# A change to a kernel

A Trainium2 kernel in Tile for eight cores. Each change is traced through the code before it is run; then its result is given, and at the end why.

## The inputs

From the reference program:

~~~python
kernel_name = 'mk_sandwich_d1_jaxref_r4_25b501'
~~~

The reference program's inputs, by name, type and shape, before any split over the cores:

~~~text
L0_attn_hidden_states: bfloat16 [16, 512, 256]
L0_attn_Wq: bfloat16 [256, 256]
L0_attn_bq: bfloat16 [256]
L0_attn_Wk: bfloat16 [256, 256]
L0_attn_bk: bfloat16 [256]
L0_attn_Wv: bfloat16 [256, 256]
L0_attn_bv: bfloat16 [256]
L0_ffn_ln_gamma: bfloat16 [256]
L0_ffn_ln_beta: bfloat16 [256]
L0_ffn_abel_w: bfloat16 [256, 256]
L0_ffn_abel_b: bfloat16 [256]
L0_ffn_moe_gate_w: bfloat16 [256, 8]
L0_ffn_moe_gate_b: bfloat16 [8]
L0_ffn_ew1: bfloat16 [8, 256, 512]
L0_ffn_eb1: bfloat16 [8, 512]
L0_ffn_ew2: bfloat16 [8, 512, 256]
L0_ffn_eb2: bfloat16 [8, 256]
L0_ffn_gens: bfloat16 [3, 256, 256]
L0_ffn_gc_w: bfloat16 [512, 1]
L0_ffn_gc_b: bfloat16 [1]
~~~

## The kernel

This version passes the check below. Parts that the changes do not touch are left out, as marked.

~~~python
import heapq
from contextlib import ExitStack
import concourse.bass as bass
import concourse.tile as tile
from concourse import mybir
BF = mybir.dt.bfloat16
F32 = mybir.dt.float32
F32R = mybir.dt.float32r
I32 = mybir.dt.int32
A = mybir.ActivationFunctionType
OP = mybir.AluOpType
PSUM = bass.MemoryType.PSUM
X = mybir.AxisListType.X
EPS = 1e-5
NSQ = 3
NT = 15
CORES = [list(range(8))]
def input_shard_spec():
    return {"L0_attn_hidden_states": (("core_a", "core_b", "hbm"), None, None)}
S177 = 177.0 ** 0.5
X3 = 2.0 / 3
X1 = X3 * (1 + S177) / 88
# ... lines 23 to 28 left out
PIECES = (((0, 0, 512, 0),),
          ((1, 0, 320, 192), (3, 0, 128, 64), (3, 320, 384, 0)),
          ((2, 192, 384, 0), (2, 0, 128, 192), (3, 384, 512, 320), (2, 384, 448, 448)))
PV = (((0, 0, 0, (0,)), (1, 2, 0, (0,)), (2, 4, 0, (0,)), (3, 6, 0, (0,))),
      ((0, 3, 0, (1,)), (1, 5, 0, (1,)), (2, 7, 1, (1, 1)), (0, 1, 0, (3,)), (2, 0, 2, (3, 0))),
      ((0, 3, 0, (2,)), (1, 0, 2, (2, 0)), (2, 1, 0, (2,)), (3, 7, 1, (2, 1)), (3, 5, 0, (3,))))
VZ = {(1, 1): 0, (2, 0): 1, (2, 1): 2, (3, 0): 3}
def kernel(tc, ins, outs):
    with ExitStack() as st:
        v = build(tc, ins, outs, st)
        with ExitStack() as fs:
            flag = ffn(v, fs, True)
        with tc.If(flag > 0):
            with ExitStack() as fs:
                ffn(v, fs, False)
def build(tc, ins, outs, st):
    nc = tc.nc
    W = {k[3:]: v for k, v in ins.items()}
# ... lines 47 to 49 left out
    cp = st.enter_context(tc.tile_pool(name="const", bufs=1))
    wp = st.enter_context(tc.tile_pool(name="work", bufs=2))
    xs = cp.tile([128, 2, 4, 256], BF, name="xs")
    wraw = cp.tile([128, 3, 2, 256], BF, name="wraw")
    def load_x(b, eng):
        eng.dma_start(out=xs[:, b, 1:4, :], in_=x[b, 64:448, :].rearrange("(t p) d -> p t d", p=128))
    def load_x0(b, eng):
        eng.dma_start(out=xs[0:64, b, 0, :], in_=x[b, 448:512, :])
        eng.dma_start(out=xs[64:128, b, 0, :], in_=x[b, 0:64, :])
    def load_w(i, n, eng):
        eng.dma_start(out=wraw[:, i], in_=W[n].rearrange("(o p) d -> p o d", p=128))
# ... lines 61 to 65 left out
    vec = cp.tile([48, 128], BF, name="vec")
# ... lines 67 to 69 left out
    bvb = cp.tile([128, 256], BF, name="bvb")
# ... lines 71 to 75 left out
    gens = cp.tile([128, 2, 256], BF, name="gens")
# ... lines 77 to 81 left out
    abw = cp.tile([128, 2, 264], BF, name="abw")
    nc.sync.dma_start(out=abw[:, :, 0:256], in_=W["ffn_abel_w"].rearrange("(k p) d -> p k d", p=128))
    nc.sync.dma_start(out=abw[:, :, 256:264], in_=W["ffn_moe_gate_w"].rearrange("(k p) d -> p k d", p=128))
    rowb = cp.tile([128, 264], BF, name="rowb")
# ... lines 86 to 88 left out
    gcb = cp.tile([128, 256], BF, name="gcb")
    nc.sync.dma_start(out=gcb[:], in_=W["ffn_gc_w"].rearrange("d o -> o d")[:, 0:256].broadcast_to([128, 256]))
    gcbias = cp.tile([128, 1], BF, name="gcbias")
    nc.sync.dma_start(out=gcbias[:], in_=W["ffn_gc_b"].rearrange("(o d) -> o d", o=1).broadcast_to([128, 1]))
    eb2 = cp.tile([8, 256], BF, name="eb2")
    nc.sync.dma_start(out=eb2[:], in_=W["ffn_eb2"][:, :])
    w1 = cp.tile([128, 8, 2, 512], BF, name="w1")
    w2 = cp.tile([128, 8, 4, 256], BF, name="w2")
# ... lines 97 to 100 left out
    zs = nc.dram_tensor("moe_zs", [NT * 128, 256], BF)
    ys = nc.dram_tensor("moe_ys", [NT * 128, 256], F32)
    ident = cp.tile([128, 128], BF, name="ident")
# ... lines 104 to 106 left out
    onesr = cp.tile([1, 128], BF, name="onesr")
    dve.memset(onesr[:], 1.0)
    dz = cp.tile([128, 512], BF, name="dz")
    dve.memset(dz[:], 0.0)
    epst = cp.tile([128, 1], F32, name="epst")
# ... lines 112 to 115 left out
    apl = ps.enter_context(tc.tile_pool(name="apl", bufs=1))
    scp = ps.enter_context(tc.tile_pool(name="scp", bufs=3, space=PSUM))
    ctp = ps.enter_context(tc.tile_pool(name="ctp", bufs=1, space=PSUM))
    gnp = ps.enter_context(tc.tile_pool(name="gnp", bufs=1, space=PSUM))
    gb = lambda n: gnp.tile([128, 512], F32, name=n, tag="genb")
    gbh = lambda n: gnp.tile([128, 1024], BF, name=n, tag="genb")
    sct = lambda n: scp.tile([128, 2, 512], F32, name=n, tag="sc")
    ctref = [ctp.tile([128, 512], F32, name="ct", tag="ct")]
    def warm(n, cols=512):
        p = sct("warm")
        for _ in range(n):
            pe.matmul(p[:, 0, 0:cols], lhsT=dz[:, 0:128], rhs=dz[:, 0:cols], start=True, stop=True)
    def warm_ct(n):
        for _ in range(n):
            pe.matmul(ctref[0][:, 272:512], lhsT=dz[:, 0:128], rhs=dz[:, 0:240], start=False, stop=True, skip_group_check=True)
    wT = apl.tile([128, 3, 2, 256], BF, name="wT")
    NP = 4
    pbuf = [apl.tile([128, 19, 64], BF, name=f"pbuf{i}") for i in range(NP)]
    va = [apl.tile([128, 4, 16, 17], BF, name=f"va{b}") for b in range(2)]
    vz = [apl.tile([128, 4, 16, 17], BF, name=f"vz{b}") for b in range(2)]
    qT = [apl.tile([128, 2, 2, 512], BF, name=f"qT{b}") for b in range(2)]
    kT = [apl.tile([128, 2, 512], BF, name=f"kT{b}") for b in range(2)]
    xn = [apl.tile([128, 4, 256], BF, name=f"xn{b}") for b in range(2)]
    xnT = [apl.tile([128, 2, 512], BF, name=f"xnT{b}") for b in range(2)]
    iota8 = cp.tile([128, 8], F32, name="iota8")
    base8 = cp.tile([128, 8], F32, name="base8")
    ones8 = cp.tile([128, 8], F32, name="ones8")
    off8 = cp.tile([128, 8], F32, name="off8")
    thr = cp.tile([128, 3], F32, name="thr")
    tri = cp.tile([128, 128], BF, name="tri")
    onesq = cp.tile([128, 128], BF, name="onesq")
    ebase = cp.tile([128, 4], F32, name="ebase")
    neghalf = cp.tile([128, 4], F32, name="neghalf")
    pool.memset(neghalf[:], -0.5)
    identx = cp.tile([128, 128], F32, name="identx")
    identf = cp.tile([128, 128], F32R, name="identf")
    qmask = cp.tile([128, 2], F32, name="qmask")
    pi = cp.tile([128, 2], mybir.dt.int32, name="pi")
# ... lines 154 to 156 left out
    def pool_setup(b):
        if b == 0:
            for t in pbuf:
                pool.memset(t[:, 0, :], 0.0)
                pool.memset(t[:, 1:19, :].rearrange("p (s c) w -> p s c w", s=2)[:, :, 8, :], 0.0)
        pool.memset(va[b][:, :, :, 16:17], 1.0)
        pool.memset(vz[b][:], 0.0)
# ... lines 164 to 179 left out
    def prow(dst, var):
        tv = wp.tile([128, 4], F32, name="rs_e")
        pool.tensor_scalar(tv[:], var, EPS, None, op0=OP.add)
        pool.tensor_tensor(dst, tv[:], neghalf[:], op=OP.pow)
    def stats(src, n, name):
        bn = wp.tile([128, 4, 6], F32, name="bn")
        mv = wp.tile([128, 4, 2], F32, name="mv_" + name)
        for t in range(n):
            dve.bn_stats(bn[:, t, :], src(t))
        for t in range(n):
            dve.bn_aggr(mv[:, t, :], bn[:, t, :])
        return mv
    def w_transposes(i, tp):
        for k in range(2):
            for o in range(2):
                pe.transpose(tp[:, (k * 2 + o) * 128:(k * 2 + o + 1) * 128], wraw[:, i, o, k * 128:(k + 1) * 128], ident[:])
    vecT = cp.tile([128, 48], F32, name="vecT")
    vecb = cp.tile([128, 2], F32, name="vecb")
# ... lines 198 to 200 left out
    def xn_apply(b, t, mv, r, eng):
        eng.tensor_scalar(xn[b][:, t, :], xs[:, b, t, :], mv[:, t, 0:1], r[:, t:t + 1], op0=OP.subtract, op1=OP.mult)
    def q_evac(b, m, par, c0, n, p):
        dve.tensor_scalar(qT[b][:, par, m, c0:c0 + n], p, vecb[:, m:m + 1], qmask[:, par:par + 1], op0=OP.add, op1=OP.mult)
    def qk_mm(b, m, i, c0, n, p):
        for k in range(2):
            pe.matmul(p, lhsT=wT[:, i, k, m * 128:(m + 1) * 128], rhs=xnT[b][:, k, c0:c0 + n], start=(k == 0), stop=(k == 1))
    def bg_qk(b, m):
        p = gb("k_ps")
        qk_mm(b, m, 1, 0, 512, p[:])
        dve.tensor_copy(kT[b][:, m, :], p[:])
        yield
        p = gb("q_ps")
        qk_mm(b, m, 0, 0, 512, p[:])
        q = wp.tile([128, 512], BF, name="qtmp")
        dve.tensor_scalar(q[:], p[:], vecb[:, m:m + 1], None, op0=OP.add)
        for par in range(2):
            dve.tensor_scalar(qT[b][:, par, m, :], q[:], qmask[:, par:par + 1], None, op0=OP.mult)
    def v_part(b, tt, p):
        for u in range(2):
            t = 2 * tt + u
            for k in range(2):
                pe.matmul(p[:, u * 256:u * 256 + 256], lhsT=xnT[b][:, k, t * 128:(t + 1) * 128], rhs=wT[:, 2, k, :],
                          start=(k == 0), stop=(k == 1))
        dve.tensor_tensor(va[b][:, 2 * tt:2 * tt + 2, :, 0:16], p.rearrange("p (t h d) -> p t h d", t=2, d=16),
                          bvb[:].rearrange("p (h d) -> p h d", d=16).unsqueeze(1).broadcast_to([128, 2, 16, 16]), op=OP.add)
        for (t, up), i in VZ.items():
            if t // 2 == tt:
                lo = 64 * up
                pool.tensor_copy(vz[b][lo:lo + 64, i], va[b][lo:lo + 64, t])
    def bg_v(b):
        for tt in range(2):
            v_part(b, tt, gb("v_ps")[:])
            yield
    ctxn = [cp.tile([128, 4, 256], F32, name=f"ctxn{b}") for b in range(2)]
    rec = [cp.tile([128, 4, 4, 4], F32, name=f"rec{b}") for b in range(2)]
# ... lines 237 to 257 left out
    def expo(u):
        act.activation(u["pb"][:, 1:19, :].rearrange("p (s c) w -> p s (c w)", s=2)[:, :, 0:512],
                       u["sc"][:], A.Exp, scale=0.25)
    def pv(u):
        b, m, par, pb = u["b"], u["m"], u["par"], u["pb"]
        if u["first"]:
            ctref[0] = ctp.tile([128, 512], F32, name="ct", tag="ct")
# ... lines 265 to 277 left out
    x2 = [cp.tile([128, 4, 256], F32, name=f"x2_{b}") for b in range(2)]
    zT = [cp.tile([128, 2, 512], BF, name=f"zT{b}") for b in range(2)]
    sc1 = [cp.tile([128, 4, 2], F32, name=f"sc1_{b}") for b in range(2)]
    WT = [cp.tile([8, 512], BF, name=f"WT{b}") for b in range(2)]
    Wd = [cp.tile([128, 4, 8], F32, name=f"Wd{b}") for b in range(2)]
    def mid(b, gb, gbh, routed):
        split = False
        mv = stats(lambda t: ctxn[b][:, t, :], 4, "ln2")
        r = wp.tile([128, 4], F32, name="r_ln2")
        prow(r[:], mv[:, :, 1])
        yield 3.4
        for t in range(4):
            if split and t > 1:
                pool.tensor_scalar(x2[b][:, t, :], ctxn[b][:, t, :], r[:, t:t + 1], None, op0=OP.mult)
                pool.tensor_tensor(x2[b][:, t, :], x2[b][:, t, :], xs[:, b, t, :], op=OP.add)
            else:
                dve.scalar_tensor_tensor(x2[b][:, t, :], ctxn[b][:, t, :], r[:, t:t + 1], xs[:, b, t, :],
                                         op0=OP.mult, op1=OP.add)
        dve.scalar_tensor_tensor(sc1[b][:, :, 1], mv[:, :, 0], -1.0, r[:], op0=OP.mult, op1=OP.mult)
        yield 2.8 if split else 1.5
        mv2 = stats(lambda t: x2[b][:, t, :], 4, "ln3")
        r2 = wp.tile([128, 4], F32, name="r2")
        v2 = wp.tile([128, 4], F32, name="v2")
# ... lines 301 to 303 left out
        z = wp.tile([128, 4, 256], BF, name="z")
        for t in range(4):
            (pool if split and t > 1 else dve).tensor_scalar(z[:, t, :], x2[b][:, t, :], mv2[:, t, 0:1], r2[:, t:t + 1],
                                                             op0=OP.subtract, op1=OP.mult)
        prow(sc1[b][:, :, 0], mv2[:, :, 1])
        yield 2.8 if split else 1.6
        tp = gbh("ztp")
        for k in range(2):
            for t in range(4):
# ... lines 313 to 315 left out
        yield 2.0
        lg = gb("lg")
        for t in range(4):
            o = lg[:, t * 8:t * 8 + 8]
            for k in range(2):
                pe.matmul(o, lhsT=zT[b][:, k, t * 128:(t + 1) * 128], rhs=abw[:, k, 256:264], start=(k == 0), stop=False)
            pe.matmul(o, lhsT=onesq[:], rhs=rowb[:, 256:264], start=False, stop=True)
        L = wp.tile([128, 4, 8], F32, name="L")
        dve.tensor_copy(L[:], lg[:, 0:32].rearrange("p (t e) -> p t e", e=8))
        mx = wp.tile([128, 4, 8], F32, name="mx")
        mi = wp.tile([128, 4, 8], mybir.dt.uint32, name="mi")
# ... lines 327 to 330 left out
        d = wp.tile([128, 4], F32, name="dd")
        dve.tensor_tensor(d[:], mx[:, :, 1], mx[:, :, 0], op=OP.subtract)
        dve.tensor_scalar(d[:], d[:], -80.0, None, op0=OP.max)
        dx = wp.tile([128, 4], F32, name="dx")
        pool.tensor_tensor(dx[:], ebase[:], d[:], op=OP.pow)
        ww = wp.tile([128, 4, 2], F32, name="ww")
        s = wp.tile([128, 4], F32, name="ds")
        pool.tensor_scalar(s[:], dx[:], 1.0, None, op0=OP.add)
        idf = wp.tile([128, 4, 2], F32, name="idf")
        dve.tensor_copy(idf[:], mi[:, :, 0:2])
        oh = wp.tile([128, 4, 2, 8], F32, name="oh")
        ohw = wp.tile([128, 4, 2, 8], F32, name="ohw")
        dve.tensor_tensor(oh[:], idf[:].unsqueeze(3).broadcast_to([128, 4, 2, 8]),
                          iota8[:].unsqueeze(1).unsqueeze(1).broadcast_to([128, 4, 2, 8]), op=OP.is_equal)
        if routed:
            yield from route(z, oh, gb)
        else:
            yield 4
        dve.reciprocal(ww[:, :, 0], s[:])
# ... lines 350 to 353 left out
        if routed:
            dve.tensor_copy(w0[:], ww[:])
    def w_transpose(b, gbh):
        wt_ps = gbh("wt_ps")
        for t in range(4):
            pe.transpose(wt_ps[0:8, t * 128:(t + 1) * 128], Wb[b][:, t, :], ident[:])
        dve.tensor_copy(WT[b][:], wt_ps[0:8, 0:512])
    Wb = [cp.tile([128, 4, 8], BF, name=f"Wb{b}") for b in range(2)]
    w0 = cp.tile([128, 4, 2], F32, name="w0")
    slot = cp.tile([128, 4, 2], I32, name="slot")
    ovexp = cp.tile([1, 8], I32, name="ovexp")
    zg = cp.tile([128, NT - 4, 256], BF, name="zg")
    onehot = cp.tile([128, 4, 4, 128], BF, name="onehot")
    iota128 = cp.tile([128, 128], BF, name="iota128")
    ztok = []
    zgT = cp.tile([128, 2, (NT + 1) * 128], BF, name="zgT")
    def route(z, oh, gb):
        M = wp.tile([128, 4, 8], BF, name="M")
# ... lines 372 to 381 left out
        r3 = rk[:, 0:32].rearrange("p (t e) -> p t e", e=8)
        bc = lambda a: a[:].unsqueeze(1).broadcast_to([128, 4, 8])
        gt = wp.tile([128, 8, 3], F32, name="gt")
        dve.tensor_tensor(gt[:], rk[:, 32:40].unsqueeze(2).broadcast_to([128, 8, 3]),
                          thr[:].unsqueeze(1).broadcast_to([128, 8, 3]), op=OP.is_gt)
        rb = wp.tile([128, 4, 8], F32, name="rb")
        ov = wp.tile([128, 8], F32, name="ov")
        dve.tensor_reduce(ov[:], gt[:], axis=X, op=OP.add)
        dve.tensor_tensor(rb[:], r3, bc(base8), op=OP.add)
        end = wp.tile([128, 8], F32, name="end")
        dve.tensor_tensor_scan(end[:], ones8[:], ov[:], 0.0, op0=OP.mult, op1=OP.add)
        dl = wp.tile([128, 8], F32, name="dl")
        dve.tensor_tensor(dl[:], end[:], ov[:], op=OP.subtract)
        dve.scalar_tensor_tensor(dl[:], dl[:], 128.0, off8[:], op0=OP.mult, op1=OP.add)
        pos = wp.tile([128, 4, 8], F32, name="pos")
        dve.scalar_tensor_tensor(pos[:], r3, 128.0, bc(dl), op0=OP.is_ge, op1=OP.mult)
        dve.tensor_tensor(pos[:], pos[:], rb[:], op=OP.add)
        ps_ = wp.tile([128, 4, 2, 8], F32, name="ps_")
        dve.tensor_tensor(ps_[:], oh[:], pos[:].unsqueeze(2).broadcast_to([128, 4, 2, 8]), op=OP.mult)
        sf = wp.tile([128, 4, 2], F32, name="sf")
# ... lines 402 to 404 left out
        for k in range(2):
            for t in range(4):
                i = pool.indirect_dma_start(out=zs[:, :], out_offset=bass.IndirectOffsetOnAxis(ap=slot[:, t, k:k + 1], axis=0),
                                            in_=z[:, t, :], in_offset=None)
                for q in prev:
                    tc.declare_no_dep(i.ins, q, reason="each token and choice has its own row")
                prev.append(i.ins.name)
        zv = zs[:, :].rearrange("(s p) d -> p s d", p=128)
# ... lines 413 to 415 left out
        rr = wp.tile([128, 4, 4], F32, name="rr")
        dve.scalar_tensor_tensor(rr[:], M[:, :, 0:4], -1000.0, r3[:, :, 0:4], op0=OP.mult, op1=OP.add)
        dve.tensor_scalar(rr[:], rr[:], 1000.0, None, op0=OP.add)
        cmp = wp.tile([1, 8, 8], F32, name="cmp")
        dve.tensor_tensor(cmp[:], end[0:1, :].unsqueeze(1).broadcast_to([1, 8, 8]),
                          iota8[0:1, :].unsqueeze(2).broadcast_to([1, 8, 8]), op=OP.is_le)
        oe = wp.tile([1, 8], F32, name="oe")
# ... lines 423 to 430 left out
    def gathered0(gb, i, eng):
        p = gb("zg0")
        for k in range(2):
            for t in range(4):
                pe.matmul(p[:, k * 256:k * 256 + 256], lhsT=ztok[0][:, t, k * 128:(k + 1) * 128],
                          rhs=onehot[:, t, 2 * i:2 * i + 2, :].rearrange("p e s -> p (e s)"), start=(t == 0), stop=(t == 3))
        for k in range(2):
            dst = zgT[:, k, 256 * i:256 * i + 256]
            if eng[k] is dve:
                dve.tensor_scalar(dst, p[:, k * 256:k * 256 + 256], gam(k), bet(k), op0=OP.mult, op1=OP.add)
            else:
                act.activation(dst, p[:, k * 256:k * 256 + 256], A.Identity, scale=gam(k), bias=bet(k))
    def gathered(gbh):
        for g in range(1, 4):
            n = min(4, NT - 4 * g)
            tp = gbh("zgtp")
            for k in range(2):
                for s in range(n):
                    pe.transpose(tp[:, k * 512 + s * 128:k * 512 + (s + 1) * 128], zg[:, 4 * g - 4 + s, k * 128:(k + 1) * 128], ident[:])
            dve.tensor_scalar(zgT[:, 0, g * 512:g * 512 + n * 128], tp[:, 0:n * 128], gam(0), bet(0), op0=OP.mult, op1=OP.add)
            act.activation(zgT[:, 1, g * 512:g * 512 + n * 128], tp[:, 512:512 + n * 128], A.Identity, scale=gam(1), bias=bet(1))
            yield 1.5
    Rx = cp.tile([128, 2, 264], BF, name="Rx")
    ex_all = cp.tile([128, 8, 260], F32R, name="ex_all")
    mine = cp.tile([128, 260], F32R, name="mine")
    chk = cp.tile([128, 4], F32, name="chk")
    onesf = cp.tile([128, 2], F32R, name="onesf")
    epl = ps.enter_context(tc.tile_pool(name="epl", bufs=1))
    et = lambda n: epl.tile([128, 512], F32R, name=n)
    k_ = lambda t: t.rearrange("p (k c) -> p k c", k=2)
    def prod(gb, lT, r):
        p = gb("ex_ps")
        lk = k_(lT) if len(lT.shape) == 2 else lT
        for m in range(2):
            for k in range(2):
                pe.matmul(p[:, m * 256:(m + 1) * 256], lhsT=lk[:, k, m * 128:(m + 1) * 128], rhs=k_(r)[:, k, :],
                          start=(k == 0), stop=(k == 1))
        return p[:]
    def check_sums(b):
        g = wp.tile([128, 64], F32, name="chk_t")
        r = rec[b][:].rearrange("p a c d -> p (a c d)")
        dve.tensor_scalar(g[:], r, 2.0 ** -80, None, op0=OP.is_ge)
        dve.scalar_tensor_tensor(g[:], r, 2.0 ** 60, g[:], op0=OP.is_le, op1=OP.mult, accum_out=chk[:, b:b + 1])
    def expm_local(NSQ, gb, gbh, et):
# ... lines 475 to 478 left out
        pool.tensor_scalar(xB[:], g2d, X1 * 2.0 ** -NSQ, None, op0=OP.mult)
        tp = gbh("gtp")
        for k in range(2):
            for o in range(2):
# ... lines 483 to 509 left out
        F, FT = [A2, xB], [A2T, U]
# ... lines 511 to 526 left out
        R = FT[NSQ % 2]
        for k in range(2):
            blk = R[:, k * 256 + k * 128:k * 256 + k * 128 + 128]
            dve.tensor_tensor(blk, blk, ident[:], op=OP.add)
        half = act.snap((act.partition_id() // 3) % 2, min_val=0, max_val=1)
        act.activation(mine[:, 0:256].unsqueeze(1), R[:].rearrange("p (k c) -> p k c", k=2)[:, bass.ds(half, 1), :], A.Copy)
        act.activation(mine[:, 256:260], chk[:], A.Copy)
        yield
        with tc.collective(replica_groups=CORES, shared_outs=[ex_all[:]], sems=1) as cc:
# ... lines 536 to 538 left out
    def expm_join(gb, et, fast):
        ET = lambda g: ex_all[:, g:g + 4:3, 0:256]
# ... lines 541 to 552 left out
        for g in (2, 1, 0):
# ... lines 554 to 558 left out
            if g:
                v = wp.tile([128, 4], F32R, name=f"jv{g}")
                dve.tensor_copy(v[:], p[:, 0:4])
            else:
                pv_ = p[:, 0:4].rearrange("p (k a) -> p k a", a=2)[:, :, 0:1]
                dve.tensor_copy(Rx[:, :, 256:257], pv_)
                dve.tensor_tensor(Rx[:, :, 257:258], pv_, Rx[:, :, 256:257], op=OP.subtract)
            yield
            if g:
                p = prod(gb, ET(g - 1), E2[:] if g == 2 else G[:])
                if g == 2:
                    dve.tensor_copy(G[:], p)
                else:
                    dve.tensor_copy(Rx[:, :, 0:256], k_(p))
                yield
    hgb = cp.tile([128, 1], F32, name="hgb")
    pool.tensor_scalar(hgb[:], gcbias[:], 0.5, None, op0=OP.mult)
    gcf = cp.tile([128, 4], F32R, name="gcf")
    bad = cp.tile([2, 1], I32, name="bad")
    def judge(gb):
# ... lines 579 to 581 left out
        n = cp.tile([2, 8, 2], F32, name="judge_n")
        q = cp.tile([2, 8, 1], F32, name="judge_q")
        s = cp.tile([2, 2], F32, name="judge_s")
# ... lines 585 to 593 left out
    man = ExitStack()
    man.enter_context(tc.manual_schedule(engines={mybir.EngineType.PE, mybir.EngineType.Activation, mybir.EngineType.DVE}))
    mv = stats(lambda t: xs[:, 0, (t + 1) % 4, :], 4, "ln1")
    rt = wp.tile([128, 4], F32, name="rs_t")
    r = wp.tile([128, 4], F32, name="r_ln1")
    act.activation(rt[:], mv[:, :, 1], A.Ln, bias=epst[:])
    act.activation(r[:], rt[:], A.Exp, scale=-0.5)
    def w_t(i):
        p = sct("wt")[:, 0, 0:256].bitcast(BF)
        w_transposes(i, p)
        act.activation(wT[:, i].rearrange("p k d -> p (k d)"), p, A.Copy)
    warm(9)
    w_t(0)
# ... lines 607 to 609 left out
    for i, t in enumerate((1, 2, 3, 0)):
        dve.tensor_scalar(xn[0][:, t, :], xs[:, 0, t, :], mv[:, i, 0:1], r[:, i:i + 1], op0=OP.subtract, op1=OP.mult)
        for k in range(2):
            pe.transpose(tpv[:, k, t * 128:(t + 1) * 128], xn[0][:, t, k * 128:(k + 1) * 128], ident[:])
    vt = gbh("vt")
    pe.transpose(vt[:, 0:8], vec[0:8, :], ident[0:8, 0:8])
    dve.tensor_copy(xnT[0][:, 0, :], tpv[:, 0, :])
    act.activation(xnT[0][:, 1, :], tpv[:, 1, :], A.Copy)
    dve.tensor_copy(vecb[:], vt[:, 4:6])
    w_t(2)
    pq = sct("qk0")
    qk_mm(0, 0, 1, 0, 512, pq[:, 0, :])
    act.activation(kT[0][:, 0, :], pq[:, 0, :], A.Copy)
    qk_mm(0, 0, 0, 0, 512, pq[:, 1, :])
    for par in range(2):
        q_evac(0, 0, par, 0, 512, pq[:, 1, :])
    wg = gb("warm")
    for _ in range(4):
        pe.matmul(wg[:], lhsT=dz[:, 0:128], rhs=dz[:], start=True, stop=True)
    scores(units[0:2])
    def bg_front1():
        mv = stats(lambda t: xs[:, 1, t, :], 4, "ln1")
        r = wp.tile([128, 4], F32, name="r_ln1")
        prow(r[:], mv[:, :, 1])
# ... lines 634 to 636 left out
        yield 3
        tp = gbh("tp")
        for k in range(2):
            for t in range(4):
# ... lines 641 to 643 left out
    seq = [0]
    now = [0]
    def task(t, gap, gen):
        heapq.heappush(heap, (t, seq[0], gap, gen))
        seq[0] += 1
    def fill(until):
        n = 0
        while heap and heap[0][0] < until:
            t, _, gap, gen = heapq.heappop(heap)
            now[0] = t
            d = next(gen, "end")
            if d != "end":
                n += 1
                task(t + (d or gap), gap, gen)
        return n
    NS = len(units) // 2
    ex, mid0 = expm_local(NSQ, gb, gbh, et), mid(0, gb, gbh, True)
    fr, qk01, qk10, v1, qk11 = bg_front1(), bg_qk(0, 1), bg_qk(1, 0), bg_v(1), bg_qk(1, 1)
    v0 = bg_v(0)
# ... lines 663 to 667 left out
    for p in range(NS + 1):
# ... lines 669 to 671 left out
        if p:
            pv(units[2 * p - 2])
            pv(units[2 * p - 1])
            if p in (13, NS):
                check_sums(p // NS)
        for i, g in enumerate(plan.get(p, (None, None))):
            if g is not None:
                next(g, None)
            if i:
                warm_ct(nwarm.get(p, 1))
            if i == 0 and p + 1 < NS:
                scores(units[2 * p + 2:2 * p + 4])
    for g in (fr, qk01, qk10, v0, v1, qk11):
        for _ in g:
            pass
    act.preload_act_table_set("gelu_and_others")
    next(ex)
    man.close()
    ps.close()
    return locals()
def attend_guarded(v, b, gb, gbh):
    tc, nc, dve, act, pe, pool = (v[n] for n in ("tc", "nc", "dve", "act", "pe", "pool"))
    xs, wraw, vecT, bvb, ident, ctxn = (v[n] for n in ("xs", "wraw", "vecT", "bvb", "ident", "ctxn"))
    with tc.tile_pool(name="gp", bufs=2) as sp:
        mask = sp.tile([128, 4, 512], BF, name="mask", bufs=1)
        blocks = (7, 0, 1, 2, 3, 4, 5, 6)
        dve.memset(mask[:], 0.0)
        for i, q in enumerate(blocks):
            for j, k in enumerate(blocks):
                if not (q in (0, 7) or k in (0, 7) or abs(q - k) < 2):
                    dve.memset(mask[64 * (i % 2):64 * (i % 2) + 64, i // 2, 64 * j:64 * j + 64], -1e30)
        bq = sp.tile([128, 4], F32, name="bq", bufs=1)
        vq = sp.tile([4, 4, 32], BF, name="vq", bufs=1)
        dve.memset(vq[:], 0.0)
        nc.sync.dma_start(out=vq[:, :, 0:16], in_=v["W"]["attn_bq"].rearrange("(m j d) -> m j d", m=4, j=4))
        tp = gbh("g_tp")
        pe.transpose(tp[:, 0:4], vq[:].rearrange("m j d -> m (j d)"), ident[0:4, 0:4])
        dve.tensor_copy(bq[:], tp[:, 0:4])
        wqk = sp.tile([128, 2, 2, 16, 32], BF, name="wqk", bufs=1)
        wv = sp.tile([128, 2, 256], BF, name="wv", bufs=1)
        pool.memset(wqk[:], 0.0)
        for i in range(3):
            tp = gbh("g_tp")
            for k in range(2):
                for o in range(2):
                    pe.transpose(tp[:, (k * 2 + o) * 128:(k * 2 + o + 1) * 128], wraw[:, i, o, k * 128:(k + 1) * 128], ident[:])
            if i < 2:
                dve.tensor_copy(wqk[:, i, :, :, 0:16], tp[:, 0:512].rearrange("p (k h d) -> p k h d", k=2, d=16))
            else:
                dve.tensor_copy(wv[:], tp[:, 0:512].rearrange("p (k d) -> p k d", k=2))
        mv = v["stats"](lambda t: xs[:, b, t, :], 4, "ln1")
        r = sp.tile([128, 4], F32, name="g_r")
        v["prow"](r[:], mv[:, :, 1])
        xn = sp.tile([128, 4, 256], BF, name="g_xn", bufs=1)
        xnT = sp.tile([128, 2, 512], BF, name="g_xnT", bufs=1)
        tp = gbh("g_tp")
        for t in range(4):
            dve.tensor_scalar(xn[:, t, :], xs[:, b, t, :], mv[:, t, 0:1], r[:, t:t + 1], op0=OP.subtract, op1=OP.mult)
# ... lines 730 to 732 left out
        va = sp.tile([128, 4, 256], BF, name="g_va", bufs=1)
# ... lines 734 to 738 left out
        for m in range(4):
            qk = sp.tile([128, 2, 512], BF, name="g_qk")
            for i in range(2):
# ... lines 742 to 745 left out
                if i == 0:
                    dve.tensor_scalar(qk[:, 0], p[:], bq[:, m:m + 1], None, op0=OP.add)
                else:
                    dve.tensor_copy(qk[:, 1], p[:])
            for j in range(4):
                h = 4 * m + j
                for t in range(4):
# ... lines 753 to 755 left out
                    s = sp.tile([128, 512], F32, name="g_sc")
                    dve.scalar_tensor_tensor(s[:], p[:], 0.25, mask[:, t, :], op0=OP.mult, op1=OP.add)
                    mx = sp.tile([128, 3], F32, name="g_mx")
                    dve.tensor_reduce(mx[:, 0:1], s[:], axis=X, op=OP.max)
                    dve.tensor_scalar(mx[:, 1:2], mx[:, 0:1], -1.0, None, op0=OP.mult)
                    e = sp.tile([128, 512], BF, name="g_e")
                    act.activation(e[:], s[:], A.Exp, bias=mx[:, 1:2], accum_out=mx[:, 2:3])
                    dve.reciprocal(mx[:, 2:3], mx[:, 2:3])
                    tp = gbh("g_tp")
                    for k in range(4):
                        pe.transpose(tp[:, k * 128:(k + 1) * 128], e[:, k * 128:(k + 1) * 128], ident[:])
                    eT = sp.tile([128, 512], BF, name="g_eT")
# ... lines 768 to 773 left out
def ffn(v, st, fast):
    tc, nc, cp = v["tc"], v["nc"], v["cp"]
    dve, act, pe, pool = v["dve"], v["act"], v["pe"], v["pool"]
    zT, abw, rowb, gcb, hgb = (v[n] for n in ("zT", "abw", "rowb", "gcb", "hgb"))
    w1, w2, eb2, WT, Wd, Rx, x2, sc1, ident, eb1T, out = (
        v[n] for n in ("w1", "w2", "eb2", "WT", "Wd", "Rx", "x2", "sc1", "ident", "eb1T", "out"))
    gps = st.enter_context(tc.tile_pool(name="gps", bufs=2, space=PSUM, reuse_waits="tile"))
    hps = st.enter_context(tc.tile_pool(name="hps", bufs=4, space=PSUM, reuse_waits="tile"))
    yps = st.enter_context(tc.tile_pool(name="yps", bufs=2, space=PSUM, reuse_waits="tile"))
    gb = lambda n: gps.tile([128, 512], F32, name=n, tag="genb")
    gbh = lambda n: gps.tile([128, 1024], BF, name=n, tag="genb")
    if not fast:
        for b in range(2):
            attend_guarded(v, b, gb, gbh)
        with tc.tile_pool(name="gepl", bufs=1) as ep:
            for _ in v["expm_local"](12, gb, gbh, lambda n: ep.tile([128, 512], F32R, name=n)):
                pass
    hp = st.enter_context(tc.tile_pool(name="hp", bufs=2, reuse_waits="tile"))
    fp = st.enter_context(tc.tile_pool(name="fp", bufs=1, reuse_waits="tile"))
    ab = [fp.tile([128, 4, 256], F32, name=f"ab{b}") for b in range(2)]
    mixb = [fp.tile([128, 4, 256], F32, name=f"mixb{b}") for b in range(2)]
    gla = [fp.tile([128, 4], F32, name=f"gla{b}") for b in range(2)]
    acc = [fp.tile([128, 4, 256], F32, name=f"acc{b}") for b in range(2)]
    accb = [fp.tile([128, 4, 256], BF, name=f"accb{b}") for b in range(2)]
    fin = [fp.tile([128, 4, 256], BF, name=f"fin{b}") for b in range(2)]
    hpt = lambda n: v["zg"][:, 4 * (n == "jG"):4 * (n == "jG") + 4, :].rearrange("p a b -> p (a b)").bitcast(F32R)
    ovexp, zgT, slot, ys, w0 = (v[n] for n in ("ovexp", "zgT", "slot", "ys", "w0"))
    def new_h():
        return hp.tile([128, 4, 256], BF, name="h", bufs=4)
    def dense1(hf, e, d, h):
        b, c0 = hf // 2, 256 * (hf % 2)
        p = hps.tile([128, 2, 256], F32, name="h_ps", tag="h")
        for c in range(2):
            for k in range(2):
                o = (2 * d + c) * 128
                pe.matmul(p[:, c, :], lhsT=w1[:, e, k, o:o + 128], rhs=zT[b][:, k, c0:c0 + 256],
                          start=(k == 0), stop=(k == 1))
        for c in range(2):
            act.activation(h[:, 2 * d + c, :], p[:, c, :], A.Gelu, bias=eb1T(e, 2 * d + c))
    def dense2(hf, e, u, h, ref):
        b = hf // 2
        apart = hf == 3 and e == 7
        if u == 0 or apart:
            ref[:] = [yps.tile([128, 2, 256], F32, name="y_ps", tag="y")]
        p = ref[0]
        for c in range(4):
            pe.matmul(p[:, u, :], lhsT=h[:, c, u * 128:(u + 1) * 128], rhs=w2[:, e, c, :], start=(c == 0), stop=(c == 3))
        for w in ((u,) if apart else range(2) if u else ()):
            t = 2 * (hf % 2) + w
            dst = acc[b] if e < 7 else accb[b]
            dve.scalar_tensor_tensor(dst[:, t, :], p[:, w, :], Wd[b][:, t, e:e + 1], acc[b][:, t, :], op0=OP.mult, op1=OP.add)
    exps = None if not fast else list(range(8)) + list(nc.values_load_multi_w_load_instructions(
        ovexp[0:1, 0:NT - 8], engines=[mybir.EngineType.PE, mybir.EngineType.Activation], min_val=0, max_val=7,
        skip_runtime_bounds_check_because="clamped to 7 when written, a count is not negative")[1])
    def sparse1(j, u, h):
        e = exps[j]
        p = hps.tile([128, 4, 128], F32, name="h_ps", tag="h")
        for c in range(4):
            for k in range(2):
                w = w1[:, e, k, c * 128:(c + 1) * 128] if j < 8 else w1[:, bass.ds(e, 1), k, c * 128:(c + 1) * 128]
                pe.matmul(p[:, c, :], lhsT=w, rhs=zgT[:, k, j * 128:(j + 1) * 128], start=(k == 0), stop=(k == 1))
        for c in range(4):
            bias = eb1T(e, c) if j < 8 else v["vecT"][:, bass.ds(e * 4 + (10 + c), 1)]
            act.activation(h[:, c, u * 128:u * 128 + 128], p[:, c, :], A.Gelu, bias=bias)
    def sparse2(i, u, h, ref):
        j, n = 2 * i + u, min(2, NT - 2 * i)
        if u == 0:
            ref[:] = [yps.tile([128, 2, 256], F32, name="y_ps", tag="y")]
        p = ref[0]
        for c in range(4):
            w = w2[:, j, c, :] if j < 8 else w2[:, bass.ds(exps[j], 1), c, :]
            pe.matmul(p[:, u, :], lhsT=h[:, c, u * 128:u * 128 + 128], rhs=w, start=(c == 0), stop=(c == 3))
        if u == n - 1:
            y = hp.tile([128, 2, 256], F32, name="ysb", bufs=3)
            dve.tensor_copy(y[:, 0:n, :], p[:, 0:n, :])
            nc.sync.dma_start(out=ys[256 * i:256 * i + 128 * n, :].rearrange("(u p) d -> p u d", p=128), in_=y[:, 0:n, :])
    def first_parts(hf, i, h):
        if hf >= 0:
            return [lambda d=d: dense1(hf, i, d, h) for d in range(2)]
        return [lambda u=u: sparse1(2 * i + u, u, h) for u in range(min(2, NT - 2 * i))]
    def second_parts(hf, i, h):
        ref = []
        if hf >= 0:
            return [lambda u=u: dense2(hf, i, u, h, ref) for u in range(2)]
        return [lambda u=u: sparse2(i, u, h, ref) for u in range(min(2, NT - 2 * i))]
    def bias2(hf):
        b, t0 = hf // 2, 2 * (hf % 2)
        q = gb("eb2_ps")
        for u in range(2):
            t = t0 + u
            pe.matmul(q[:, u * 256:u * 256 + 256], lhsT=WT[b][:, t * 128:(t + 1) * 128], rhs=eb2[:], start=True, stop=True)
        act.activation(acc[b][:, t0:t0 + 2, :].rearrange("p t d -> p (t d)"), q[:], A.Copy)
    def combine():
        ygs = []
        for t in range(4):
            for k in range(2):
                yg = hp.tile([128, 256], F32, name="yg", bufs=8)
                pool.indirect_dma_start(out=yg[:], out_offset=None, in_=ys[:, :],
                                        in_offset=bass.IndirectOffsetOnAxis(ap=slot[:, t, k:k + 1], axis=0))
                ygs.append(yg)
        yield 1
        v["w_transpose"](0, gbh)
        yield 1.5
        for hf in range(2):
            bias2(hf)
            yield 1.5
        yield 5.5
        for hf in range(2):
            for t in (2 * hf, 2 * hf + 1):
                for k in range(2):
                    dve.scalar_tensor_tensor((accb if k else acc)[0][:, t, :], ygs[2 * t + k][:], w0[:, t, k:k + 1],
                                             acc[0][:, t, :], op0=OP.mult, op1=OP.add)
                yield 0.8
            task(now[0] + 0.5, 0, finals(hf))
            yield 3.5
    def abel(b, t):
        p = gb("ab_ps")
        for k in range(2):
            pe.matmul(p[:, 0:256], lhsT=zT[b][:, k, t * 128:(t + 1) * 128], rhs=abw[:, k, 0:256], start=(k == 0), stop=False)
        pe.matmul(p[:, 0:256], lhsT=v["onesq"][:], rhs=rowb[:, 0:256], start=False, stop=True)
        act.activation(ab[b][:, t, :], p[:, 0:256], A.Gelu)
    def gate_abel(b, t):
        junk = hp.tile([128, 256], F32, name="junk")
        dve.scalar_tensor_tensor(junk[:], ab[b][:, t, :], 0.5, gcb[:], op0=OP.mult, op1=OP.mult, accum_out=gla[b][:, t:t + 1])
        dve.tensor_tensor(gla[b][:, t:t + 1], gla[b][:, t:t + 1], hgb[:], op=OP.add)
        m = mixb[b][:, t, :]
        pool.tensor_scalar(m, x2[b][:, t, :], sc1[b][:, t, 0:1], None, op0=OP.mult)
        pool.tensor_tensor(m, m, ab[b][:, t, :], op=OP.add)
    def final(b, t):
        tp = gbh("mT_ps")
        for k in range(2):
            pe.transpose(tp[:, k * 128:(k + 1) * 128], accb[b][:, t, k * 128:(k + 1) * 128], ident[:])
        mT = hp.tile([128, 256], BF, name="mT")
        act.activation(mT[:], tp[:, 0:256], A.Copy)
        yield
        p = gb("r_ps")
        for k in range(2):
            pe.matmul(p[:, 0:258], lhsT=mT[:, k * 128:(k + 1) * 128], rhs=Rx[:, k, 0:258], start=(k == 0), stop=(k == 1))
        th = hp.tile([128, 1], F32, name="th")
        gb_ = hp.tile([128, 1], F32, name="gbias")
        dve.scalar_tensor_tensor(gb_[:], p[:, 257:258], 0.5, gla[b][:, t:t + 1], op0=OP.mult, op1=OP.add)
        act.activation(th[:], p[:, 256:257], A.Tanh, bias=gb_[:], scale=0.5)
        d = hp.tile([128, 256], F32, name="dmix")
        dve.tensor_tensor(d[:], p[:, 0:256], ab[b][:, t, :], op=OP.subtract)
        yield
        gate = hp.tile([128, 1], F32, name="gate")
        dve.tensor_scalar(gate[:], th[:], 0.5, 0.5, op0=OP.mult, op1=OP.add)
        o = hp.tile([128, 256], F32, name="omix")
        dve.scalar_tensor_tensor(o[:], d[:], gate[:], mixb[b][:, t, :], op0=OP.mult, op1=OP.add)
        bn = hp.tile([128, 6], F32, name="bnf")
        mv = hp.tile([128, 2], F32, name="mvf")
        dve.bn_stats(bn[:], o[:])
        dve.bn_aggr(mv[:], bn[:])
        r3 = hp.tile([128, 2], F32, name="r3")
        pool.tensor_scalar(r3[:, 0:1], mv[:, 1:2], EPS, None, op0=OP.add)
        pool.tensor_tensor(r3[:, 0:1], r3[:, 0:1], v["neghalf"][:, 0:1], op=OP.pow)
        pool.tensor_tensor(r3[:, 1:2], mv[:, 0:1], r3[:, 0:1], op=OP.mult)
        pool.tensor_tensor(r3[:, 1:2], sc1[b][:, t, 1:2], r3[:, 1:2], op=OP.subtract)
        yield
        o2 = hp.tile([128, 256], F32, name="o2")
        act.activation(o2[:], o[:], A.Identity, scale=r3[:, 0:1], bias=r3[:, 1:2])
        yield
        (dve if b and t > 1 else pool).tensor_tensor(fin[b][:, t, :], o2[:], x2[b][:, t, :], op=OP.add)
    all_out = [fp.tile([128, 8, 512], BF, name=f"all_out{i}") for i in range(3)]
    all_out += [fp.tile([128, 8, 256], BF, name=f"all_out{i}") for i in range(3, 5)]
    gather = []
    def open_gather():
        gather.append(st.enter_context(tc.collective(replica_groups=CORES, shared_outs=[a[:] for a in all_out], sems=5)))
        yield
    def send(i):
        b, t0, n = ((0, 0, 2), (0, 2, 2), (1, 0, 2), (1, 2, 1), (1, 3, 1))[i]
        cc = gather[0]
        every = all_out[i]
        cc.remote_dma_broadcast_einops(every[:], fin[b][:, t0:t0 + n, :].rearrange("p t d -> p (t d)"), remote_sem=cc.sems[i],
                                       repeat="R p f -> S p R f")
        cc.wait_inc(cc.sems[i], 16, acquire=[every[:]])
        ev = every[:].rearrange("p r (t d) -> p r t d", t=n)
        ov = out.rearrange("(r b) s d -> b s r d", b=2)[b]
        for u in range(n):
            t = t0 + u
            if t == 0:
                nc.sync.dma_start(out=ov[448:512], in_=ev[0:64, :, 0, :])
                nc.sync.dma_start(out=ov[0:64], in_=ev[64:128, :, 0, :])
            else:
                nc.sync.dma_start(out=ov[64 + 128 * (t - 1):64 + 128 * t], in_=ev[:, :, u, :])
    GAPS = (0.9, 0.9, 2.0, 0.8, 0)
    busy = [0]
    def finals(hf):
        b, t0 = hf // 2, 2 * (hf % 2)
        g = [final(b, t0), final(b, t0 + 1)]
        while busy[0]:
            yield 0.4
        busy[0] = 1
        for w in GAPS:
            for q in g:
                next(q, None)
            yield w
        busy[0] = 0
        send(hf)
    def last_finals(u):
        g = final(1, 2 + u)
        while busy[0]:
            yield 0.4
        for w in GAPS:
            next(g, None)
            yield w
        send(3 + u)
    def mid1_():
        yield from v["mid"](1, gb, gbh, False)
        yield 1
        v["w_transpose"](1, gbh)
        yield 1.5
        bias2(2)
        yield 1.5
        bias2(3)
    mid1 = mid1_()
    def abels(b):
        for t in range(4):
            abel(b, t)
            yield 1
            gate_abel(b, t)
            yield 0.4
    def gates(b):
        for t in range(4):
            gate_abel(b, t)
            yield
    heap, task, fill, now = v["heap"], v["task"], v["fill"], v["now"]
    heap.clear()
    if not fast:
        for b in range(2):
            for _ in v["mid"](b, gb, gbh, False):
                pass
            v["w_transpose"](b, gbh)
            for _ in abels(b):
                pass
        for g in (v["expm_join"](gb, hpt, False), open_gather()):
            for _ in g:
                pass
        for hf in range(4):
            bias2(hf)
            for e in range(8):
                h = new_h()
                for f in first_parts(hf, e, h) + second_parts(hf, e, h):
                    f()
            for u in range(2 if hf == 3 else 1):
                for _ in last_finals(u) if hf == 3 else finals(hf):
                    pass
        return
    st.enter_context(tc.manual_schedule(engines={mybir.EngineType.Pool, mybir.EngineType.PE, mybir.EngineType.Activation,
                                                 mybir.EngineType.DVE}))
    zgs, ex, mid0 = v["gathered"](gbh), v["ex"], v["mid0"]
    def exs():
        yield from ex
        g = v["expm_join"](gb, hpt, True)
        yield JOIN
        yield from g
    v["gathered0"](gb, 0, (dve, dve))
    v["gathered0"](gb, 1, (dve, act))
    hs = [(-1, i) for i in range(8)] + [(hf, e) for hf in range(2, 4) for e in range(8)]
    SF, JOIN = 2.2, 12
    now[0] = 0
    pend = []
    task(0.1, 1, mid1)
    task(0.2, 1, iter_pieces([lambda: [None for _ in mid0], lambda: abel(0, 0), lambda: abel(0, 1), lambda: next(zgs),
                              lambda: abel(0, 2), lambda: abel(0, 3)]))
    task(5.2, 2 * SF, zgs)
    task(3.5, 1.5, exs())
    task(14, 1, open_gather())
    task(7, 1.2, gates(0))
    task(20, 0.5, abels(1))
    def run(t, parts):
        for n, f in enumerate(parts):
            f()
            fill(t + SF * (n + 1) / len(parts))
    flag = None
    for i, (hf, e) in enumerate(hs):
        h = new_h()
        parts = first_parts(hf, e, h)
        if len(pend) > 1:
            q = pend.pop(0)
            two = second_parts(*q)
            parts = [x for pr in zip(parts, two) for x in pr] + parts[len(two):] + two[len(parts):]
        else:
            q = None
        run(i * SF, parts)
        pend.append((hf, e, h))
        if q and q[1] == 7:
            task((i + 1) * SF + 1, 1, combine() if q[0] < 0 else finals(q[0]))
        if i == 17:
            flag = nc.values_load(v["bad"][0:1, 0:1], min_val=0, max_val=24)
    n = len(hs)
    for q in pend:
        if q[1] < 7:
            run(n * SF, second_parts(*q))
            n += 1
    for u, f in enumerate(second_parts(*pend[-1])):
        f()
        task(n * SF + 0.5 + 0.6 * u, 1, last_finals(u))
        fill(n * SF + 1)
        n += 0.5
    fill(1e9)
    return flag
def iter_pieces(fs):
    for f in fs:
        f()
        yield 0.9
~~~

## The check

Each version is built for the chip and then run in the instruction-level simulator with its race detector on. The run must end, and the outputs must be finite and agree with the reference within bounds. A version can fail by a data race, a semaphore race, a deadlock, NaN or inf, wrong values, a read of memory that it has not written, or a refusal by the build. The simulator fills memory that was never written with NaN and refuses most reads of bytes that still belong to an earlier tile. Tile gives a tile its slot at its first write; tiles of one tag take their slots in the order in which the code first writes them, while other ready work may be reordered; a deadlock over slots is found when the kernel is built. The race detector takes semaphore waits and drains, with what follows from them, as order. Queue order serves between TensorE's matmuls and transposes, except in the row-tile case below; on another engine it does not order a compute instruction's write after an earlier compute instruction's read, whatever the distance. It also counts as data races, when nothing orders them, two engines on one PSUM bank and 32-partition quadrant, reads included; two matmuls from different row tiles of one tiling mode into one bank and quadrant; and two Pool instructions in which different Q7 cores both read or both write the same 16 partitions, the cores being counted from each operand's start partition. A wait on an engine's compute instruction covers its earlier compute instructions. Most reads of SBUF or PSUM bytes last written under another tensor's name are refused, padding included.

## Change 1, to the kernel above

~~~diff
--- before.py
+++ after.py
@@ -777,11 +777,17 @@
     zT, abw, rowb, gcb, hgb = (v[n] for n in ("zT", "abw", "rowb", "gcb", "hgb"))
     w1, w2, eb2, WT, Wd, Rx, x2, sc1, ident, eb1T, out = (
         v[n] for n in ("w1", "w2", "eb2", "WT", "Wd", "Rx", "x2", "sc1", "ident", "eb1T", "out"))
-    gps = st.enter_context(tc.tile_pool(name="gps", bufs=2, space=PSUM, reuse_waits="tile"))
-    hps = st.enter_context(tc.tile_pool(name="hps", bufs=4, space=PSUM, reuse_waits="tile"))
-    yps = st.enter_context(tc.tile_pool(name="yps", bufs=2, space=PSUM, reuse_waits="tile"))
-    gb = lambda n: gps.tile([128, 512], F32, name=n, tag="genb")
-    gbh = lambda n: gps.tile([128, 1024], BF, name=n, tag="genb")
+    gps = st.enter_context(tc.tile_pool(name="gps", bufs=1, space=PSUM, reuse_waits="tile"))
+    hps = st.enter_context(tc.tile_pool(name="hps", bufs=1, space=PSUM, reuse_waits="tile"))
+    yps = st.enter_context(tc.tile_pool(name="yps", bufs=1, space=PSUM, reuse_waits="tile"))
+    turn, held = {}, [None]
+    def tag(n, size):
+        turn[n] = (turn.get(n, -1) + 1) % size
+        if n == "g" and turn[n] == held[0]:
+            turn[n] = 1 - turn[n]
+        return f"{n}{turn[n]}"
+    gb = lambda n: gps.tile([128, 512], F32, name=n, tag=tag("g", 2))
+    gbh = lambda n: gps.tile([128, 1024], BF, name=n, tag=tag("g", 2))
     if not fast:
         for b in range(2):
             attend_guarded(v, b, gb, gbh)
@@ -802,7 +808,7 @@
         return hp.tile([128, 4, 256], BF, name="h", bufs=4)
     def dense1(hf, e, d, h):
         b, c0 = hf // 2, 256 * (hf % 2)
-        p = hps.tile([128, 2, 256], F32, name="h_ps", tag="h")
+        p = hps.tile([128, 2, 256], F32, name="h_ps", tag=tag("h", 4))
         for c in range(2):
             for k in range(2):
                 o = (2 * d + c) * 128
@@ -814,7 +820,7 @@
         b = hf // 2
         apart = hf == 3 and e == 7
         if u == 0 or apart:
-            ref[:] = [yps.tile([128, 2, 256], F32, name="y_ps", tag="y")]
+            ref[:] = [yps.tile([128, 2, 256], F32, name="y_ps", tag=tag("y", 2))]
         p = ref[0]
         for c in range(4):
             pe.matmul(p[:, u, :], lhsT=h[:, c, u * 128:(u + 1) * 128], rhs=w2[:, e, c, :], start=(c == 0), stop=(c == 3))
@@ -827,7 +833,7 @@
         skip_runtime_bounds_check_because="clamped to 7 when written, a count is not negative")[1])
     def sparse1(j, u, h):
         e = exps[j]
-        p = hps.tile([128, 4, 128], F32, name="h_ps", tag="h")
+        p = hps.tile([128, 4, 128], F32, name="h_ps", tag=tag("h", 4))
         for c in range(4):
             for k in range(2):
                 w = w1[:, e, k, c * 128:(c + 1) * 128] if j < 8 else w1[:, bass.ds(e, 1), k, c * 128:(c + 1) * 128]
@@ -838,7 +844,7 @@
     def sparse2(i, u, h, ref):
         j, n = 2 * i + u, min(2, NT - 2 * i)
         if u == 0:
-            ref[:] = [yps.tile([128, 2, 256], F32, name="y_ps", tag="y")]
+            ref[:] = [yps.tile([128, 2, 256], F32, name="y_ps", tag=tag("y", 2))]
         p = ref[0]
         for c in range(4):
             w = w2[:, j, c, :] if j < 8 else w2[:, bass.ds(exps[j], 1), c, :]
@@ -884,8 +890,9 @@
                     dve.scalar_tensor_tensor((accb if k else acc)[0][:, t, :], ygs[2 * t + k][:], w0[:, t, k:k + 1],
                                              acc[0][:, t, :], op0=OP.mult, op1=OP.add)
                 yield 0.8
-            task(now[0] + 0.5, 0, finals(hf))
-            yield 3.5
+            yield 1.5
+            finals(hf)
+            yield 3
     def abel(b, t):
         p = gb("ab_ps")
         for k in range(2):
@@ -899,23 +906,31 @@
         m = mixb[b][:, t, :]
         pool.tensor_scalar(m, x2[b][:, t, :], sc1[b][:, t, 0:1], None, op0=OP.mult)
         pool.tensor_tensor(m, m, ab[b][:, t, :], op=OP.add)
-    def final(b, t):
+    LOOSE, TIGHT = (1.5, 1.0, 1.0, 1.0, 2.4, 1.2, 0.9), (0.7, 0.4, 0.4, 0.4, 1.5, 0.6, 0.4)
+    def final(b, t, g, done):
         tp = gbh("mT_ps")
         for k in range(2):
             pe.transpose(tp[:, k * 128:(k + 1) * 128], accb[b][:, t, k * 128:(k + 1) * 128], ident[:])
         mT = hp.tile([128, 256], BF, name="mT")
         act.activation(mT[:], tp[:, 0:256], A.Copy)
-        yield
+        yield g[0]
+        while held[0] is not None:
+            yield 0.3
         p = gb("r_ps")
+        held[0] = turn["g"]
         for k in range(2):
             pe.matmul(p[:, 0:258], lhsT=mT[:, k * 128:(k + 1) * 128], rhs=Rx[:, k, 0:258], start=(k == 0), stop=(k == 1))
-        th = hp.tile([128, 1], F32, name="th")
-        gb_ = hp.tile([128, 1], F32, name="gbias")
-        dve.scalar_tensor_tensor(gb_[:], p[:, 257:258], 0.5, gla[b][:, t:t + 1], op0=OP.mult, op1=OP.add)
-        act.activation(th[:], p[:, 256:257], A.Tanh, bias=gb_[:], scale=0.5)
+        yield g[1]
+        lg = hp.tile([128, 2], F32, name="glog")
+        dve.scalar_tensor_tensor(lg[:, 0:1], p[:, 257:258], 0.5, gla[b][:, t:t + 1], op0=OP.mult, op1=OP.add)
+        dve.scalar_tensor_tensor(lg[:, 1:2], p[:, 256:257], 0.5, lg[:, 0:1], op0=OP.mult, op1=OP.add)
         d = hp.tile([128, 256], F32, name="dmix")
         dve.tensor_tensor(d[:], p[:, 0:256], ab[b][:, t, :], op=OP.subtract)
-        yield
+        held[0] = None
+        yield g[2]
+        th = hp.tile([128, 1], F32, name="th")
+        act.activation(th[:], lg[:, 1:2], A.Tanh)
+        yield g[3]
         gate = hp.tile([128, 1], F32, name="gate")
         dve.tensor_scalar(gate[:], th[:], 0.5, 0.5, op0=OP.mult, op1=OP.add)
         o = hp.tile([128, 256], F32, name="omix")
@@ -929,11 +944,13 @@
         pool.tensor_tensor(r3[:, 0:1], r3[:, 0:1], v["neghalf"][:, 0:1], op=OP.pow)
         pool.tensor_tensor(r3[:, 1:2], mv[:, 0:1], r3[:, 0:1], op=OP.mult)
         pool.tensor_tensor(r3[:, 1:2], sc1[b][:, t, 1:2], r3[:, 1:2], op=OP.subtract)
-        yield
+        yield g[4]
         o2 = hp.tile([128, 256], F32, name="o2")
         act.activation(o2[:], o[:], A.Identity, scale=r3[:, 0:1], bias=r3[:, 1:2])
-        yield
+        yield g[5]
         (dve if b and t > 1 else pool).tensor_tensor(fin[b][:, t, :], o2[:], x2[b][:, t, :], op=OP.add)
+        yield g[6]
+        done()
     all_out = [fp.tile([128, 8, 512], BF, name=f"all_out{i}") for i in range(3)]
     all_out += [fp.tile([128, 8, 256], BF, name=f"all_out{i}") for i in range(3, 5)]
     gather = []
@@ -956,28 +973,12 @@
                 nc.sync.dma_start(out=ov[0:64], in_=ev[64:128, :, 0, :])
             else:
                 nc.sync.dma_start(out=ov[64 + 128 * (t - 1):64 + 128 * t], in_=ev[:, :, u, :])
-    GAPS = (0.9, 0.9, 2.0, 0.8, 0)
-    busy = [0]
     def finals(hf):
         b, t0 = hf // 2, 2 * (hf % 2)
-        g = [final(b, t0), final(b, t0 + 1)]
-        while busy[0]:
-            yield 0.4
-        busy[0] = 1
-        for w in GAPS:
-            for q in g:
-                next(q, None)
-            yield w
-        busy[0] = 0
-        send(hf)
+        task(now[0], 0, final(b, t0, LOOSE, lambda: None))
+        task(now[0] + 2.6, 0, final(b, t0 + 1, LOOSE, lambda: send(hf)))
     def last_finals(u):
-        g = final(1, 2 + u)
-        while busy[0]:
-            yield 0.4
-        for w in GAPS:
-            next(g, None)
-            yield w
-        send(3 + u)
+        return final(1, 2 + u, TIGHT, lambda: send(3 + u))
     def mid1_():
         yield from v["mid"](1, gb, gbh, False)
         yield 1
@@ -1015,9 +1016,12 @@
                 h = new_h()
                 for f in first_parts(hf, e, h) + second_parts(hf, e, h):
                     f()
-            for u in range(2 if hf == 3 else 1):
-                for _ in last_finals(u) if hf == 3 else finals(hf):
-                    pass
+            if hf == 3:
+                for u in range(2):
+                    task(now[0], 0, last_finals(u))
+            else:
+                finals(hf)
+            fill(1e9)
         return
     st.enter_context(tc.manual_schedule(engines={mybir.EngineType.Pool, mybir.EngineType.PE, mybir.EngineType.Activation,
                                                  mybir.EngineType.DVE}))
@@ -1030,7 +1034,7 @@
     v["gathered0"](gb, 0, (dve, dve))
     v["gathered0"](gb, 1, (dve, act))
     hs = [(-1, i) for i in range(8)] + [(hf, e) for hf in range(2, 4) for e in range(8)]
-    SF, JOIN = 2.2, 12
+    SF, JOIN = 2.5, 13
     now[0] = 0
     pend = []
     task(0.1, 1, mid1)
@@ -1038,9 +1042,9 @@
                               lambda: abel(0, 2), lambda: abel(0, 3)]))
     task(5.2, 2 * SF, zgs)
     task(3.5, 1.5, exs())
-    task(14, 1, open_gather())
-    task(7, 1.2, gates(0))
-    task(20, 0.5, abels(1))
+    task(16, 1, open_gather())
+    task(9, 1.2, gates(0))
+    task(23, 0.5, abels(1))
     def run(t, parts):
         for n, f in enumerate(parts):
             f()
@@ -1058,7 +1062,7 @@
         run(i * SF, parts)
         pend.append((hf, e, h))
         if q and q[1] == 7:
-            task((i + 1) * SF + 1, 1, combine() if q[0] < 0 else finals(q[0]))
+            task((i + 1) * SF + 1.5, 1, combine() if q[0] < 0 else later(finals, q[0]))
         if i == 17:
             flag = nc.values_load(v["bad"][0:1, 0:1], min_val=0, max_val=24)
     n = len(hs)
@@ -1077,3 +1081,6 @@
     for f in fs:
         f()
         yield 0.9
+def later(f, *a):
+    f(*a)
+    yield
~~~

### Trace

1. Hunks in order.
 - ffn pools: `gps`, `hps`, `yps` go to `bufs=1`. Tags become g0/g1, h0–h3 and y0/y1, picked by `tag`, with `held` steering the g choice.
 - dense1, dense2, sparse1, sparse2: only the tag argument changes.
 - combine: `finals(hf)` becomes a plain call, with pauses 1.5 and 3.
 - final: delays come from `g`; `r_ps` sets `held`; `glog` replaces `gbias` and the Tanh bias; Tanh reads SBUF; `done()` ends it.
 - finals, last_finals: the busy lock goes, and each row tile becomes its own heap task.
 - Slow path: finals are queued, then `fill(1e9)` runs.
 - Times: SF 2.5, JOIN 13, open_gather 16, gates 9, abels 23, finals at +1.5; `later` is a new wrapper.

2. PSUM space. A g tile is 512 fp32 or 1024 bf16, so 2 KiB. An h tile is 2·256 or 4·128 fp32, so 2 KiB. A y tile is 2 KiB. Two, four and two tags at one buffer each make 8 banks, and the Trainium skill's PSUM page gives 8 banks of 2 KiB per partition. It fits exactly, as 2+4+2 did before.

3. The tag counter. The first call gives `(-1+1)%2 = 0`, so g0, then g1, then g0. With `held[0]=0`, a call that would reach 0 is turned to 1; the next gives 0 again and is turned to 1. Every other user therefore takes g1 until `held[0] = None`. Only `final` sets `held`, directly after its own `gb("r_ps")`, so `turn["g"]` is that tile's index. A second `final` loops in `while held[0] is not None: yield 0.3`. There is never more than one holder.

4. Can a tile be wanted before its predecessor's last reader is emitted? With fixed tags that could be a build deadlock. `mT_ps` is copied by ACT before `yield g[0]`. `r_ps` is the only printed one open over a yield, and `held[0] = None` comes after the `dmix` subtraction, its last reader. h tiles are written and read by Gelu inside one call. A y tile is opened at u=0 and read in the last part, u=1 where there are two. With `apart`, each u opens and reads its own. Parts of one second_parts finish before the next one starts, so only one y is open at a time. The left-out lines of mid, expm_join and attend_guarded are not guessed at; with no holder the counter alternates two banks.

5. Do the `hp` tiles of `final` (two buffers each) overflow now that the busy lock is gone? Start times come from hs: hs[7] is popped at i=9, so combine starts at 10·2.5+1.5 = 26.5. Its resumes are 27.5, 29, 30.5, 32, 37.5, 38.3, 39.1, 40.6. At 40.6 finals(0) starts tiles A (40.6) and B (43.2). Then 43.6, 44.4, 45.2, 46.7: finals(1) starts E (46.7) and F (49.3). hs[15] is popped at i=17, so finals(2) starts at 18·2.5+1.5 = 46.5 with C (46.5) and D (49.1). Four finals nearly coincide, and B is still open.

6. `r_ps` times. C takes it at 48.0 and frees it at 49.0. E tries at 48.2, 48.5, 48.8 and takes it at 49.1, freeing at 50.1. D takes it at 50.6 and frees at 51.6. F tries at 50.8, 51.1, 51.4 and takes it at 51.7, freeing at 52.7. B held it from 44.7 to 45.7, outside this window.

7. Lifetimes from there, in first-write order.
 - mT: C 46.5–48.0, E 46.7–49.1, D from 49.1, F from 49.3. D needs C's slot, free at 48.0. F needs E's, free at 49.1.
 - glog: C 49.0–50.0, E 50.1–51.1, D 51.6, F 52.7. No conflict.
 - dmix: C 49.0–51.0, E 50.1–52.1, D 51.6–53.6, F 52.7–54.7. D needs C (51.0), F needs E (52.1).
 - omix and r3: B 47.7–50.1, C 51.0–53.4, E 52.1–54.5, D 53.6–56.0, F 54.7–57.1. E needs B (50.1), D needs C (53.4), F needs E (54.5). The last two margins are only 0.2.
 - o2: C 53.4–54.6, E 54.5–55.7, D 56.0–57.2, F 57.1–58.3. Free in time.
 Does granular `fill(until)` disturb this? The heap pops by t, and each next time is `t + (d or gap)`, so emission order follows these numbers whatever `until` is. No third live tile occurs.

8. Tail. One leftover, hs[22], runs at 60. Tile G starts at 25·2.5+0.5 = 63.0, and H at 25.5·2.5+0.5+0.6 = 64.85. All earlier finals have ended by about 59.2. Two tiles on two buffers close this at once.

9. Operands of the new gate code. `lg[:, 0:1]` takes `p[:, 257:258]` from PSUM and `gla` from SBUF; `lg[:, 1:2]` takes `p[:, 256:257]` and `lg[:, 0:1]`. Each has one PSUM tensor, within the limit of one PSUM tensor input per VectorE instruction in the Trainium skill's PSUM page. The second reads what the first wrote on the same engine; that tile dependency is tracked and gets its wait. The value is 0.5·p256 + 0.5·p257 + gla, which equals the old Tanh argument. ACT no longer reads `r_ps`, so only PE writes and DVE reads meet in that tile.

10. Are inputs emitted before use? gates(0) run at 9 to 12.6, after the abel(0, t) calls at 1.1, 2.0, 3.8 and 4.7. abels(1) run from 23 to about 28.6, before 46.5. mid1's printed yields put zT[1] around 6.6–8.6, and dense1 for hf 2 starts at 20. zgs group 1 is emitted at 2.9, group 2 at 5.2 and group 3 at 6.7; the sparse pairs need them at 5, 10 and 15. `hpt` reuses zg no earlier than 16.5. Join takes a few steps of 1.5 after that, and Rx is first read at 42.1. The flag load at i=17 moves to 42.5, later than before.

11. Sends. `done` of the second tile calls `send(hf)`. The first tile's fin is emitted earlier: C at 54.6 against D's send at 58.1, E at 55.7 against F's at 59.2. Order is 0, 2, 1, 3, 4 on every core, each with its own `cc.sems[i]` and all_out. One wait belongs to each semaphore, and all cores wait symmetrically.

12. Slow path. `finals` is now plain, its tasks go to the cleared heap, and `fill(1e9)` drains them before the next hf. For hf 3, two TIGHT tiles start together; one waits in steps of 0.3 behind a hold of 0.4. `open_gather` has already run. `later` yields None once and its re-queued task then ends, so nothing recurs.

13. Weighing. No fault was found in the printed lines. The riskiest new access is the fourth interleaved final's omix and r3 slot reuse, closed by E's read at 54.5 against F's write at 54.7. The held r_ps bank is closed by `turn[n] = 1 - turn[n]` and by the release after its last reader. What remains is a g tile kept open over yields in left-out lines. The forecast is that the version should pass.

Verdict before the run: it passes the check (chance of passing: 82 in 100).

### Result

The version passed the check.

## Why change 1 passed

A near version deadlocked:

~~~text
concourse.bass_interp.DeadlockException: Deadlock detected!
Tile mT_ps_2708 (needed by I-2709, InstMatmult from kernel.py::912) is waiting for a slot of tag 'g1' of pool 'gps' (bufs=1); all of that tag's slots are held by r_ps_2700.
If the tiles on a line above must be live at the same time, raise bufs= for their tag or give some of them another tag.
Core 0, ins I-2710, InstMatmult from kernel.py::912 deadlocked waiting for instruction I-2709, InstMatmult from kernel.py::912 to start in instruction I-2710
Core 0, ins I-2712, InstActivation from kernel.py::914 deadlocked waiting for instruction I-2709, InstMatmult from kernel.py::912 to complete in instruction I-2712
[cut]
~~~

From that version to this one:

~~~diff
--- before.py
+++ after.py
@@ -781,7 +781,9 @@
     hps = st.enter_context(tc.tile_pool(name="hps", bufs=1, space=PSUM, reuse_waits="tile"))
     yps = st.enter_context(tc.tile_pool(name="yps", bufs=1, space=PSUM, reuse_waits="tile"))
-    turn = {}
+    turn, held = {}, [None]
     def tag(n, size):
         turn[n] = (turn.get(n, -1) + 1) % size
+        if n == "g" and turn[n] == held[0]:
+            turn[n] = 1 - turn[n]
         return f"{n}{turn[n]}"
     gb = lambda n: gps.tile([128, 512], F32, name=n, tag=tag("g", 2))
@@ -905,5 +907,4 @@
         pool.tensor_scalar(m, x2[b][:, t, :], sc1[b][:, t, 0:1], None, op0=OP.mult)
         pool.tensor_tensor(m, m, ab[b][:, t, :], op=OP.add)
-    busy = [0]
     LOOSE, TIGHT = (1.5, 1.0, 1.0, 1.0, 2.4, 1.2, 0.9), (0.7, 0.4, 0.4, 0.4, 1.5, 0.6, 0.4)
     def final(b, t, g, done):
@@ -914,8 +915,8 @@
         act.activation(mT[:], tp[:, 0:256], A.Copy)
         yield g[0]
-        while busy[0]:
+        while held[0] is not None:
             yield 0.3
-        busy[0] = 1
         p = gb("r_ps")
+        held[0] = turn["g"]
         for k in range(2):
             pe.matmul(p[:, 0:258], lhsT=mT[:, k * 128:(k + 1) * 128], rhs=Rx[:, k, 0:258], start=(k == 0), stop=(k == 1))
@@ -926,5 +927,5 @@
         d = hp.tile([128, 256], F32, name="dmix")
         dve.tensor_tensor(d[:], p[:, 0:256], ab[b][:, t, :], op=OP.subtract)
-        busy[0] = 0
+        held[0] = None
         yield g[2]
         th = hp.tile([128, 1], F32, name="th")
~~~

The weakest place is the one printed g tile left open across pauses: `r_ps` is written, then `yield g[1]` lets other heap tasks emit before DVE reads it. With one buffer per tag, any other g tile that falls on that tag in the gap must wait for a slot that is freed only by reads emitted later. The manually scheduled engines follow emission order, so those reads stand behind whatever DVE work was emitted before them; where some of that work needs matmuls behind the blocked transpose, the wait never ends. The printed part of the message stops before DVE's place in the cycle.

The near version shows it: `mT_ps_2708` waits for tag `'g1'`, "all of that tag's slots are held by r_ps_2700". There `busy` kept a second `r_ps` from opening, but plain alternation in `tag` still gave `r_ps`'s bank to a later transpose tile.

Here `held[0] = turn["g"]` records the bank, `turn[n] = 1 - turn[n]` sends every other g tile to the second one, and `held[0] = None` stands after the `dmix` subtraction, the last reader. The other printed g tiles are written and read with no pause between, so they can share that second bank. `while held[0] is not None` keeps a second holder out.

The rule comes from the message and the code: under a manual schedule, a one-buffer tag must not be asked for again before its holder's last reader is emitted where that reader then stands behind work that needs what the blocked write holds up.

On a chip. No chip run of this version is shown, and a pass in the simulator leaves that open.

The trace in hindsight. The forecast was right. Steps 3 and 4 decided it: one holder, every other g request turned away, release after the last read. Step 13's "closed by `turn[n] = 1 - turn[n]`" names the line whose absence deadlocked the near version.

That `abel`, `bias2`, `w_transpose` and `gathered` each write their tile and read it with no yield between holds on recount. Step 5's combine times, 26.5 to 46.7, and step 6's hold intervals also recount correctly.

One figure in step 10 is wrong: 42.5 is where the run of i=17 starts, but `flag = nc.values_load` stands after that run, whose last `fill` goes to 45.0 (39.6 before the change). The load is still later than before, so the conclusion stands.

The doubt about g tiles in the left-out lines of `mid`, `expm_join` and `attend_guarded` is settled for this run by the pass. Step 10's zT[1] timing rested on the printed yields of `mid` alone; left-out yields are not in it.

To carry over. When a rotating tag with one buffer replaces a shared pool tag under a manual schedule, find each tile kept open across a pause and check that no other request in that pause can land on its tag.
